# A change to a kernel

A Trainium2 kernel in raw Bass. Each change is traced through the code before it is run; then its result is given, and at the end why.

## The inputs

From the reference program:

~~~python
kernel_name = 'mk_adj_resnorm_d4_adj_r2_609c71'
~~~

The reference program's inputs, by name, type and shape:

~~~text
x: float32 [4096, 64]
adj: float32 [4096, 4096]
L0_gnn_W: float32 [2, 128, 64]
L1_gnn_W: float32 [64, 64]
L1_gnn_b: float32 [64]
L2_gnn_weight: float32 [4, 64, 64]
L3_gnn_W: float32 [64, 64]
L3_gnn_att_self: float32 [8, 8]
L3_gnn_att_neigh: float32 [8, 8]
L3_gnn_bias: float32 [8, 8]
~~~

## The kernel

This version passes the check below. Parts that the changes do not touch are left out, as marked.

~~~python
from contextlib import ExitStack
import concourse.bass as bass
from concourse import mybir
F32 = mybir.dt.float32
U32 = mybir.dt.uint32
I32 = mybir.dt.int32
ALU = mybir.AluOpType
ACT = mybir.ActivationFunctionType
X = mybir.AxisListType.X
P = 128
QUAD = 32
N, F = 4096, 64
H, D = 8, 8
BLOCKS = N // P
PANELS = 8
PB = BLOCKS // PANELS
PANEL = N // PANELS
QUARTERS = 4
TILE = PB * PANEL
TILES = 4
TURN_BANKS, MORE_BANKS = 3, 4
RING = 10
SLOTS = RING + TILES
SEGMENTS = PANELS
CUTS = 3
WIDE = 8
LAST_NORMS = [range(0, 8), range(8, 16), range(16, 24), range(24, 32)]
EPS = 1e-5
NEG = -1e10
HOP1, HOP2, PULL, COLUMN, BELOW, CHEB1, CHEB2, CHEB3 = range(8)
# ... lines 31 to 43 stand in the diff
        return [i] + list(range(i))
    if stage == CHEB3:
        return list(range(i, PANELS))
    return [i] + list(range(PANELS - 1, i, -1))
def is_fused(stage, i, k):
    return k < i if stage in (HOP1, CHEB2) else stage == CHEB1 and k > i
AGAIN = {0: (2, 3), 1: (2, 3), 2: (3,), 3: (3,)}
def is_early(i, k):
    return k // 2 not in AGAIN.get(i, ())
def is_again(i, k):
    return not is_early(i, k)
def is_turned(stage, i, k):
    return stage == HOP1 or stage == HOP2 and is_again(i, k)
def is_kept(stage, i, k):
# ... lines 58 to 83 stand in the diff
    return [k for k in (2 * c, 2 * c + 1) if k >= first]
def sequence():
    seq = squares(HOP1)
    for p, square in enumerate(HOP2_LIST):
# ... lines 88 to 96 stand in the diff
PULL_LIST = [s for s in SEQUENCE if s[0] in (PULL, COLUMN)]
PULL_NO = {s: n for n, s in enumerate(PULL_LIST)}
MULT_LIST = [s for s in SEQUENCE if s not in PULL_NO]
MULT_NO = {s: n for n, s in enumerate(MULT_LIST)}
TURN_LIST = [s for s in MULT_LIST if s[0] in (HOP1, HOP2) and is_turned(*s)]
TURN_NO = {s: n for n, s in enumerate(TURN_LIST)}
SCAN_NO = {s: n for n, s in enumerate(squares(HOP1))}
def last_scan(load):
    if len(load) == 4 and load[0] == HOP1:
        return max(SCAN_NO[HOP1, load[1], k] for k in (2 * load[2], 2 * load[2] + 1))
    return SCAN_NO.get(load)
def is_paired(stage, i, k):
    return stage == HOP1 and (i > 0 or k > 3) or stage == HOP2 and is_again(i, k)
HELD_TO = 5
def is_swapped(k, r):
# ... lines 112 to 123 stand in the diff
        return [load for r in pair(i + 1, c)
                for load in (halves(COLUMN, r, i // 2) if is_swapped(i, r) else [(BELOW, i, r)])]
    return [item]
# ... lines 127 to 166 stand in the diff
        for _ in range(PB):
            use = len(of)
            bank = use % (MORE_BANKS if square[0] == HOP1 else TURN_BANKS)
            of.append(bank)
            free.append(last.get(bank, -1) + 1)
            last[bank] = use
    return of, free
TURN_BANK, TURN_FREE = turn_banks()
def saves():
    count, of = [0] * TILES, {}
    for square in TURN_LIST:
        count[tile_slot(square)] += is_kept(*square)
        of[square] = count[tile_slot(square)]
    return of
SAVES = saves()
# ... lines 182 to 188 stand in the diff
        if stage not in (PULL, COLUMN, BELOW):
            to = far if is_far(stage, i, c) else near
            if (stage, i) not in to:
                to.append((stage, i))
    return {key: n for n, key in enumerate(near)}, {key: n for n, key in enumerate(far)}
NEAR_NO, FAR_NO = sum_order()
SENT = [s for s in SEQUENCE if s[0] == PULL]
SENT_NO = {s: n for n, s in enumerate(SENT)}
BROUGHT = [s for s in SEQUENCE if s[0] == BELOW]
BROUGHT_NO = {s: n for n, s in enumerate(BROUGHT)}
FIRST_BELOWS = len(belows(6) + belows(5) + belows(4))
LAST_OF = {}
for _square in MULT_LIST:
    LAST_OF[_square if _square[0] == BELOW else _square[:2] + (is_far(*_square),)] = MULT_NO[_square]
SUMS = [(stage, i) for stage in (HOP1, HOP2, CHEB1, CHEB2, CHEB3) for i in ROW_ORDER[stage]]
SUM_NO = {key: n for n, key in enumerate(SUMS)}
SUM_ROWS = {HOP1: "hop1", HOP2: "hop2", CHEB1: "t1", CHEB2: "t2", CHEB3: "f3"}
SUMMED_NO = {key: n for n, key in enumerate(s for s in SUMS if s[0] != CHEB3 or s[1])}
def bank_order():
    rows, flips = [], []
    for i in ROW_ORDER[HOP1]:
        flips.append(("x0", i))
# ... lines 211 to 217 stand in the diff
            flips.append(("x1", i))
    rows.append(("hop2", ROW_ORDER[HOP2][-1]))
    rows += [("pulled", k) for k in Y2_ORDER]
    for i in ROW_ORDER[CHEB1]:
        if i < PANELS - 1:
            rows.append(("t1", i + 1))
        flips.append(("y2", i))
    rows.append(("t1", 0))
    rows += [("t2", i) for i in ROW_ORDER[CHEB2]]
# ... lines 227 to 230 left out
    return {key: n for n, key in enumerate(rows)}, {key: n for n, key in enumerate(flips)}
ROWS_NO, FLIP_NO = bank_order()
CUT_PANELS = [(CHEB1, i) for i in (4, 3, 2, 1, 0)] + [(CHEB2, i) for i in range(2, PANELS)]
CUTS_WITH = {key: range(n * CUTS, min(BLOCKS, (n + 1) * CUTS)) for n, key in enumerate(CUT_PANELS)}
FLIP_YS = [key for key in FLIP_NO if key[0] == "y3"]
FLIP_STAGE = {"x0": HOP1, "x1": HOP2, "y2": CHEB1}
# ... lines 237 to 246 left out
def build(nc, x, adj, w_hop, w_gcn, b_gcn, w_cheb, w_gat, att_self, att_neigh, b_gat, out):
    ctx = ExitStack()
    with ctx:
# ... lines 250 to 260 left out
        shared = sb("shared", [P, QUARTERS, PANEL])
        low = sb("low", [P, PANELS, PANEL])
        below = sb("below", [P, QUARTERS, PANEL])
# ... lines 264 to 312 left out
        pe_near = ps("pe_near", [P, PANEL])
        pe_far = ps("pe_far", [P, PANEL])
# ... lines 315 to 327 left out
        multiplied = sem("multiplied")
        pulled = sem("pulled")
        halved = sem("halved")
        near_taken = sem("near_taken")
        far_taken = sem("far_taken")
# ... lines 333 to 380 left out
        def bank_of(item):
            if item[0] == PULL:
                return (pe_far, pe_more)[SENT_NO[item] % 2]
            if item[0] == COLUMN:
                return pe_turn[item[1] % 2]
            n = BROUGHT_NO[item]
            return (pe_near, pe_turn[2], pe_far, pe_more)[n if n < FIRST_BELOWS else n % 2]
        def turn_bank(use):
            return (pe_turn + [pe_more])[TURN_BANK[use]]
        def swap_bank(b):
            return (pe_far, pe_more, pe_turn[1], pe_turn[0])[b]
# ... lines 392 to 399 left out
            return pairs[:, :, 0, 0:2, :]
        def side(i):
            return slice(F * (i % 2), F * (i % 2) + F)
        def slot_of(s):
            return arena[:, s * TILE:(s + 1) * TILE].rearrange("p (m n) -> p m n", m=PB)
        def lying(square, m):
# ... lines 406 to 414 stand in the diff
        def half_of(stage, i):
            return half_sums[:, SUM_NO[stage, i] % 2, :]
        def sum_side(stage, i):
            if stage == CHEB1:
                return side(i)
            return slice(0, F) if stage == HOP1 else slice(F, P)
        def flip_side(stage, i):
            return slice(F, P) if sum_side(stage, i).start == 0 else slice(0, F)
        def unnormed_of(i):
            return second_hop[:, :, :] if ROW_ORDER[CHEB3].index(i) % 2 else spare[:, 0, :, :]
        def feats_bank(i):
            if i == ROW_ORDER[CHEB3][-1]:
                return pe_turn[0][:, :].rearrange("p (b n) -> p b n", b=PB)
            return pe_rows
        def flip_y_of(key):
            return flipped_y[:, FLIP_YS.index(key) % 2, :]
        def await_sums(eng, stage, i):
            n = SUM_NO[stage, i]
            if n >= 2:
                before, j = SUMS[n - 2]
                eng.wait_ge(rows_filled, ROWS_NO[SUM_ROWS[before], j] + 1)
        def await_flips(eng, key):
            n = FLIP_YS.index(key)
# ... lines 438 to 456 left out
        def _(sp):
            def await_slot(square):
                gone = AFTER[square]
                if gone is None:
                    return
                if gone[0] == "tile":
                    sp.wait_ge(multiplied, MULT_NO[gone[1]] + 1)
                    sp.wait_ge(stored[tile_slot(gone[1])], 16 * SAVES[gone[1]])
                    return
                user = LOAD_LAST[gone][1]
# ... lines 467 to 470 left out
                else:
                    sp.wait_ge(multiplied, MULT_NO[user] + 1)
                if last_scan(gone) is not None:
                    sp.wait_ge(scanned, last_scan(gone) + 1)
            def load(square):
                await_slot(square)
                if len(square) == 4:
                    _, i, c, half = square
                    rows, two = i * PANEL + half * (PANEL // 2), 2 * PANEL
                    sp.dma_start(arena[:, SLOT[square] * TILE:(SLOT[square] + 1) * TILE].rearrange("p (m n) -> p m n", m=PB // 2),
                                 adj[rows:rows + PANEL // 2, c * two:(c + 1) * two].rearrange("(m p) j -> p m j", p=P))\
                        .then_inc(loaded[SLOT[square]], 16)
                    return
                stage, i, k = square
                if stage == HOP1:
                    source = adj[i * PANEL:(i + 1) * PANEL, k * PANEL:(k + 1) * PANEL]
                else:
                    r, c = (k, i) if stage == BELOW else (i, k)
                    by = kept_by(r, c)
                    sp.wait_ge(stored[tile_slot(by)], 16 * SAVES[by])
                    sp.dma_start(slot_of(SLOT[square]).rearrange("p m n -> p (m n)"), turned_dram[r, c])\
                        .then_inc(loaded[SLOT[square]], 16)
                    return
                sp.dma_start(slot_of(SLOT[square]), source.rearrange("(m p) j -> p m j", p=P))\
                    .then_inc(loaded[SLOT[square]], 16)
            load(LOAD_LIST[0])
            for n, square in enumerate(LOAD_LIST[1:]):
                load(square)
                if n < PANELS:
                    sp.dma_start(rows_of(x0, n), rows_of(x_rows, n)).then_inc(x_loaded[n], 16)
            for n, i in enumerate(ROW_ORDER[CHEB3]):
# ... lines 502 to 527 left out
        def _(pool):
            for source, w, k in wb_loads:
                for half in range(2):
                    pool.dma_start(wb[F * half:F * half + F, w:w + k, F * half:F * half + F], source)\
# ... lines 532 to 534 left out
            for i, count in enumerate((heads_read, probs_ready, probs_turned, probs_copied)):
                pool.memset(lead[:, 2, i:i + 1], 0.0).then_inc(count, 1)
# ... lines 537 to 558 left out
        def _(pe):
            seen = set()
            passed = {"rows": 0, "flips": 0}
            def have(square):
                if square not in seen:
                    seen.add(square)
                    pe.wait_ge(loaded[SLOT[square]], 16 * LOADS[square])
            def turn(place):
# ... lines 567 to 570 left out
                for load in loads_of(square):
                    have(load)
                for b in range(PB):
                    use = PB * n + b
                    need(pe, evacuated, TURN_FREE[use])
                    for m in range(PB):
                        ins = pe.transpose(turn_bank(use)[:, m * P:(m + 1) * P],
                                           lying(square, m)[:, b * P:(b + 1) * P], ident[:, :])
# ... lines 579 to 585 stand in the diff
                stage, i, k = square
                both, far = is_fused(*square), is_far(*square)
                mates = [c for c in columns(stage, i) if is_far(stage, i, c) == far]
                first, last = k == mates[0], k == mates[-1]
                bank = pe_far if far else pe_near
                if first and far:
                    need(pe, far_taken, FAR_NO[stage, i])
                elif first:
                    need(pe, near_taken, NEAR_NO[stage, i])
                for b in range(PB):
# ... lines 596 to 598 left out
                    if both:
                        ins = pe.matmul(bank[:, :], vectors[:, k * PB + b, slot:slot + 2, :].rearrange("p a f -> p (a f)"),
                                        tile, start=(first and b == 0), stop=(last and b == PB - 1))
                    else:
                        ins = pe.matmul(bank[side(b), :], vectors[:, k * PB + b, slot, :], tile,
                                        start=(first and b < 2), stop=(last and b >= 2))
                ins.then_inc(multiplied, 1)
            def multiply_below(item):
                _, k, c = item
                held = pair(k + 1, c)
                n, bank = BROUGHT_NO[item], bank_of(item)
                if n == 0:
                    pe.wait_ge(near_taken, NEAR_NO[CHEB1, PANELS - 1])
# ... lines 612 to 614 left out
                for b in range(PB):
                    for r in held:
                        if is_swapped(k, r):
                            tile = lying((COLUMN, r, k), b)
                            pe.wait_ge(swapped_back, PB * SWAPS.index((k, r)) + b + 1)
                        else:
                            have((BELOW, k, r))
                            tile = slot_of(SLOT[BELOW, k, r])[:, b, :]
                        lone = len(held) == 1
                        ins = pe.matmul(bank[side(b if lone else r), :], vectors[:, k * PB + b, 0, :], tile,
                                        start=(b <= lone), stop=(b >= PB - 1 - lone))
                ins.then_inc(multiplied, 1)
# ... lines 627 to 629 left out
            def pull_row(i):
                pe.wait_ge(z_ready, ROW_ORDER[HOP2].index(i) + 1)
                for item in pulls(i):
                    n, bank = SENT_NO[item], bank_of(item)
                    if n == 0:
                        pe.wait_ge(far_taken, FAR_NO[CHEB1, PANELS - 2])
                        pe.wait_ge(evacuated, PB * PANELS * PANELS)
                    need(pe, sent_taken, n - 1)
                    for load in loads_of(item):
                        have(load)
                    for m in range(PB):
# ... lines 641 to 653 stand in the diff
                    for load in loads_of(item):
                        have(load)
# ... lines 656 to 662 stand in the diff
                passed["rows"] += 1
                need(pe, rows_taken, ROWS_NO[key])
            def next_flip(key):
                assert FLIP_NO[key] == passed["flips"], key
                passed["flips"] += 1
                need(pe, flip_taken, FLIP_NO[key])
            def flip(key, source, i):
                next_flip(key)
# ... lines 671 to 681 left out
            def hop1_rows(i):
# ... lines 683 to 686 left out
                pe.wait_ge(summed, SUMMED_NO[HOP1, i] + 1)
                project(F, [(sums_of(HOP1, i), stack[:, S_H1, :])])
            for i in ROW_ORDER[HOP1]:
                for at, k in enumerate(columns(HOP1, i)):
                    turn(MULT_NO[HOP1, i, k] + 1)
# ... lines 692 to 695 left out
                    multiply((HOP1, i, k), 0)
                    if at == 0:
                        flip(("x0", i), x0, i)
                    if at == 1 and i:
                        hop1_rows(i - 1)
            def hop2_rows(i):
                next_rows(("hop2", i))
                pe.wait_ge(flip_taken, FLIP_NO["x1", i] + 1)
                pe.wait_ge(summed, SUMMED_NO[HOP2, i] + 1)
                project(F, [(sums_of(HOP2, i), stack[:, S_H2, :])])
            for p, (_, i, k) in enumerate(HOP2_LIST):
                turn(MULT_NO[HOP2, i, k] + 1)
# ... lines 708 to 714 stand in the diff
                if k == columns(HOP2, i)[0]:
# ... lines 716 to 724 stand in the diff
                if k >= PANELS - 2:
                    pe.wait_ge(sent_taken, len(SENT))
                    project(F, [(pulled_acc[:, k // 2, :], weights)])
                else:
                    pe.wait_ge(pull_joined, QUARTERS - 1 - k // 2)
                    project(F, [(pulled_sums[:, k // 2, :], weights)])
            def below_rows(k, swaps=()):
                pe.wait_ge(y2_ready, Y2_ORDER.index(k) + 1)
                for at, item in enumerate(belows(k)):
                    multiply_below(item)
                    for n in swaps[at:at + 1]:
                        swap(n)
            def swap(n):
                k, r = SWAPS[n]
                for b in range(PB):
                    if n:
                        pe.wait_ge(swapped_back, PB * (n - 1) + b + 1)
                    elif b < 2:
                        pe.wait_ge(brought_taken, FIRST_BELOWS)
                    else:
                        pe.wait_ge(column_taken, QUARTERS - 1)
                    for m in range(PB):
                        ins = pe.transpose(swap_bank(b)[:, m * P:(m + 1) * P],
# ... lines 748 to 764 stand in the diff
            below_rows(4)
            swap(0)
            pulled_rows(1)
            below_rows(3, (1, 2))
            pulled_rows(0)
            below_rows(2, (3, 4, 5))
# ... lines 771 to 773 left out
            def t1_rows(i):
                next_rows(("t1", i))
                pe.wait_ge(flip_taken, FLIP_NO["y2", i] + 1)
                pe.wait_ge(summed, SUMMED_NO[CHEB1, i] + 1)
                project(P, [(sums_of(CHEB1, i), stack_wide[:, S_ODD if i % 2 else S_EVEN, :])])
            pe.wait_ge(brought_taken, len(BROUGHT))
            for i in ROW_ORDER[CHEB1]:
                for at, k in enumerate(columns(CHEB1, i)):
                    if k == i + 1:
                        pe.wait_ge(t1_ready, PANELS - k)
                    multiply((CHEB1, i, k), 0)
                    if at == 0:
# ... lines 786 to 796 left out
            for i in ROW_ORDER[CHEB2]:
                for at, k in enumerate(columns(CHEB2, i)):
# ... lines 799 to 801 left out
                    if at == 0 and i:
                        t2_rows(i - 1)
            def filter3(i):
                next_rows(("f3", i))
                if i:
                    pe.wait_ge(summed, SUMMED_NO[CHEB3, i] + 1)
                if is_far(CHEB3, i, i):
                    pe.wait_ge(far_taken, FAR_NO[CHEB3, i] + 1)
                else:
                    pe.wait_ge(near_taken, NEAR_NO[CHEB3, i] + 1)
                project(F, [(sums_of(CHEB3, i), stack[:, S_C3, :])])
# ... lines 813 to 819 left out
            def feats_of(i):
                if i == ROW_ORDER[CHEB3][-1]:
# ... lines 822 to 831 left out
            for p in CHEB3_STEPS:
                if p < len(CHEB3_LIST):
# ... lines 834 to 836 left out
                    multiply((CHEB3, i, k), 2)
# ... lines 838 to 847 left out
            with pe.If(one == 0):
# ... lines 849 to 853 left out
                for g in range(2):
                    with pe.Fori(0, BLOCKS) as b:
                        pe.wait_ge(heads_read, b + (g * BLOCKS + 1))
                        for h in range(4):
                            first = 4 * BLOCKS * g + h
                            pe.wait_ge(probs_ready, b * 4 + (first + 2))
                            for c in range(9):
                                if c < 8:
                                    if c >= 2:
                                        pe.wait_ge(probs_copied, b * 32 + (8 * first + c))
                                    else:
                                        pe.wait_ge(probs_copied, b * 32 + (8 * first + 1))
# ... lines 866 to 869 left out
                                if c >= 1:
                                    pe.wait_ge(probs_copied, b * 32 + (8 * first + c + 1))
                                    for t in range(4):
                                        j = 4 * (c - 1) + t
                                        head = (4 * g + h) * D
                                        ins = pe.matmul(pe_near[:, h * D:(h + 1) * D],
# ... lines 876 to 881 left out
        def _(act):
            act.wait_ge(consts_ready, P // QUAD)
            act.activation(neg_max[:, 0:1], ident[:, 0:1], ACT.Copy)
            def save(n):
                square = TURN_LIST[n]
                if is_kept(*square):
                    _, i, k = square
                    act.wait_ge(evacuated, PB * n + PB)
                    act.dma_start(turned_dram[i, k], tile_of(square).rearrange("p b n -> p (b n)"))\
                        .then_inc(stored[tile_slot(square)], 16)
            def evacuate(place):
                square = MULT_LIST[place]
                if square not in TURN_NO:
                    return
                n = TURN_NO[square]
                if n >= TILES:
# ... lines 898 to 910 stand in the diff
                await_sums(act, stage, i)
                act.activation(sums_of(stage, i), pe_near[:, :], ACT.Copy).then_inc(near_taken, 1)
            def take_third(i):
                far = is_far(CHEB3, i, i)
                half = slice(0, F) if i else slice(0, P)
                act.wait_ge(multiplied, LAST_OF[CHEB3, i, far] + 1)
                await_sums(act, CHEB3, i)
# ... lines 918 to 929 stand in the diff
                act.wait_ge(multiplied, LAST_OF[stage, i, False] + 1)
                await_sums(act, stage, i)
                act.activation(sums_of(stage, i)[half, :], pe_near[half, :], ACT.Copy).then_inc(halved, 1)
            def take_flip(name, i):
                stage = FLIP_STAGE[name]
                half = flip_side(stage, i)
                act.wait_ge(flip_filled, FLIP_NO[name, i] + 1)
                await_sums(act, stage, i)
                act.activation(sums_of(stage, i)[half, :], pe_flip[0:F, :], ACT.Copy).then_inc(flip_taken, 1)
            def take_rows(key, to, function):
                act.wait_ge(rows_filled, ROWS_NO[key] + 1)
                act.activation(to, pe_rows[:, :, 0:F], function).then_inc(rows_taken, 1)
            evacuate(0)
            for i in ROW_ORDER[HOP1]:
                for at, k in enumerate(columns(HOP1, i)):
                    evacuate(MULT_NO[HOP1, i, k] + 1)
                    if at == 0:
                        take_flip("x0", i)
                    if k == [c for c in columns(HOP1, i) if c >= i][-1]:
                        take_halves(HOP1, i)
                    if at == 1 and i:
                        take_rows(("hop1", i - 1), rows_of(x1, i - 1), ACT.Tanh)
# ... lines 952 to 963 stand in the diff
                if k == columns(HOP2, i)[0]:
                    take_flip("x1", i)
                if p == HOP2_END[i]:
                    take_halves(HOP2, i)
                if MULT_LIST[MULT_NO[HOP2, i, k]] == TURN_LIST[-1]:
                    save(len(TURN_LIST) - 1)
            tanh_hop2(ROW_ORDER[HOP2][-1])
            def take_column(c):
                act.wait_ge(pulled, PULL_NO[column_pulls(c)[-1]] + 1)
                act.activation(pulled_sums[:, c, :], pe_turn[c % 2][:, :], ACT.Copy).then_inc(column_taken, 1)
            for c in (2, 1, 0):
                take_column(c)
            for n, (k, r) in enumerate(SWAPS):
                act.wait_ge(swapped, PB * (n + 1))
                for b in range(PB):
                    act.activation(lying((COLUMN, r, k), b), swap_bank(b)[:, :], ACT.Copy).then_inc(swapped_back, 1)
            for i in ROW_ORDER[CHEB1]:
                take_side(CHEB1, i)
                take_flip("y2", i)
            act.wait_ge(centered, 1)
            act.activation(gat_w[:, :, :].rearrange("p h w -> p (h w)"), pe_turn[0][:, 0:2 * (F + 2 * H)], ACT.Copy)\
                .then_inc(center_taken, 1)
            for i in ROW_ORDER[CHEB2]:
                take_near(CHEB2, i)
            for p in CHEB3_STEPS:
                for j in cheb3_due(p, 0):
                    take_third(j)
                for j in cheb3_due(p, Y3_AFTER):
                    key = ("y3", j)
                    act.wait_ge(flip_filled, FLIP_NO[key] + 1)
                    await_flips(act, key)
                    act.activation(flip_y_of(key), pe_flip[:, 0:PANEL // 2], ACT.Copy).then_inc(flip_taken, 1)
            act.wait_ge(verdict_ready, 1)
            one = act.value_load(onehot[0:1, 0:1], min_val=0, max_val=1)
            with act.If(one == 0):
                for g in range(2):
                    with act.Fori(0, BLOCKS) as b:
                        for h in range(4):
                            first = 4 * BLOCKS * g + h
                            act.wait_ge(scores_ready, b * 4 + first + 1)
                            act.wait_ge(probs_turned, b * 32 + (8 * first + 1))
                            act.activation(probs(), scores(), ACT.Exp, bias=neg_max[:, h:h + 1],
                                           accum_out=weight_sum[:, h:h + 1]).then_inc(probs_ready, 1)
                            for c in range(8):
                                act.wait_ge(probs_turned, b * 32 + (8 * first + c + 2))
                                act.activation(low[:, c % TILES, :], pe_turn[c % 2][:, :], ACT.Copy)\
# ... lines 1010 to 1012 left out
        def _(dve):
            links = {"before": 0, "here": 0}
# ... lines 1015 to 1019 left out
            def join():
                count = links["before"] + links["here"]
                if loop:
                    var, start, per = loop[0]
                    count = var * per + (count - start * per)
                dve.wait_ge(vec, count)
# ... lines 1026 to 1028 left out
            def enter(var, start, per):
                links["before"] += links["here"]
                links["here"] = 0
                loop.append((var, start, per))
            def leave(turns):
                per = loop.pop()[2]
                assert links["here"] == per, f"a turn of the loop has {links['here']} links, not {per}"
                links["before"] += per * turns
# ... lines 1037 to 1043 left out
            def wide(a, count):
                return a.unsqueeze(2).to_broadcast([P, count, F])
            def for_all(i, count):
                return per_row[:, i, :].unsqueeze(1).to_broadcast([P, count, F])
            def work_of(count, room=spare):
                return room[:, 0, 0:count, :]
            def norm(count, to, room=spare):
                work, square = work_of(count, room), room[:, 1, 0:count, :]
                total = rowsum[:, 0:count]
                link(dve.tensor_reduce(total, work, X, ALU.add))
                link(dve.scalar_tensor_tensor(work, wide(total, count), -1.0 / F, work, ALU.mult, ALU.add))
                link(dve.tensor_tensor(square, work, work, ALU.mult))
                link(dve.tensor_reduce(total, square, X, ALU.add))
                v = root_x[:, 0:count]
                link(dve.tensor_scalar(v, total, 1.0 / F, EPS, ALU.mult, ALU.add))
                inverse_root(root_y[:, 0:count], v, root_t[:, 0:count])
                scale = wide(root_y[:, 0:count], count)
# ... lines 1061 to 1063 left out
            def scan(square):
                _, i, k = square
                for load in loads_of(square):
                    dve.wait_ge(loaded[SLOT[load]], 16 * LOADS[load])
# ... lines 1068 to 1095 left out
            for half in range(2):
                dve.memset(wb[F * half:F * half + F, 0:10, F - F * half:2 * F - F * half], 0.0)\
                    .then_inc(weights_zeroed, 1)
            def stack_weights():
# ... lines 1100 to 1112 left out
                for h in range(2):
                    half = side(h)
                    weights = wb[half, W_GAT, half]
                    mark(dve.tensor_copy(gat_w[half, h, 0:F], weights))
                    for s in range(2):
                        mark(dve.tensor_tensor(spare[half, 0, s, :], weights, per_row[half, 1 + s, :], ALU.mult))
                join()
                for h in range(2):
                    half = side(h)
                    link(dve.tensor_reduce(gat_w[half, h, F:F + 2 * H].rearrange("p (s h) -> p s h", s=2),
                                           spare[half, 0, 0:2, :].rearrange("p s (h d) -> p s h d", h=H), X, ALU.add))
                link(dve.memset(center[:, :], 0.0))
                for h in range(2):
                    mark(dve.memset(center[side(h), side(h)], -1.0 / F))
                join()
                dve.tensor_tensor(center[:, :], center[:, :], ident[:, :], ALU.add).then_inc(stack_ready, 1)
            def add_halves(stage, i):
# ... lines 1130 to 1136 stand in the diff
                    dve.wait_ge(far_taken, FAR_NO[HOP1, i] + 1)
                    ins = dve.tensor_tensor(to, to, low[half, i, :], ALU.add)
                ins.then_inc(summed, 1)
            for square in squares(HOP1):
                scan(square)
                if SCAN_NO[square] == 0:
                    stack_weights()
                    dve.wait_ge(consts_zeroed, 3)
                if square[2] == columns(HOP1, square[1])[1] and square[1]:
                    add_halves(HOP1, square[1] - 1)
                    name_cuts(square[1] - 1)
            add_halves(HOP1, PANELS - 1)
            def find_degrees():
                dve.wait_ge(evacuated, PB * TURN_NO[squares(HOP1)[-1]] + PB)
# ... lines 1151 to 1156 left out
            def norm_hop2(i):
                n = ROW_ORDER[HOP2].index(i)
# ... lines 1159 to 1166 left out
            def add_pulled(i):
                for item in pulls(i):
# ... lines 1169 to 1173 left out
            for p in range(len(HOP2_LIST)):
                for i in hop2_due(p, "rows"):
                    if i not in EARLY_SUMS.values():
                        add_halves(HOP2, i)
                    if i in EARLY_SUMS:
                        add_halves(HOP2, EARLY_SUMS[i])
# ... lines 1180 to 1184 left out
            last = ROW_ORDER[HOP2][-1]
            add_halves(HOP2, last)
            for i in late_pulls():
                add_pulled(i)
            norm_hop2(last)
            add_pulled(last)
            def join_pulled(c):
                dve.wait_ge(column_taken, QUARTERS - 1 - c)
# ... lines 1193 to 1195 left out
            def norm_pulled(k):
                dve.wait_ge(rows_filled, ROWS_NO["pulled", k] + 1)
                need(dve, y2_ready, Y2_ORDER.index(k))
# ... lines 1199 to 1204 left out
            def add_below(k):
                for item in belows(k):
                    dve.wait_ge(multiplied, LAST_OF[item] + 1)
                    need(dve, brought_taken, BROUGHT_NO[item])
                    lone = len(pair(k + 1, item[2])) == 1
                    half = slice(F if lone else 0, P)
                    to = below[half, item[2], :]
                    if lone:
                        link(dve.tensor_tensor(to, bank_of(item)[0:F, :], to, ALU.add))
                    dve.tensor_tensor(to, bank_of(item)[half, :], to, ALU.add).then_inc(brought_taken, 1)
# ... lines 1215 to 1254 left out
            def add_side(i):
                half, other = sum_side(CHEB1, i), flip_side(CHEB1, i)
                to = sums_of(CHEB1, i)[half, :]
                dve.wait_ge(halved, SUM_NO[CHEB1, i] + 1)
                dve.tensor_tensor(to, pe_near[other, :], to, ALU.add).then_inc(near_taken, 1)
                dve.wait_ge(near_taken, NEAR_NO[CHEB1, i] + 1)
                if i:
                    ins = dve.tensor_tensor(to, to, below[half, i // 2, :], ALU.add)
# ... lines 1263 to 1266 left out
            def add_low(i):
                dve.wait_ge(near_taken, NEAR_NO[CHEB2, i] + 1)
                to = sums_of(CHEB2, i)[F:P, :]
                return dve.tensor_tensor(to, to, low[F:P, i, :], ALU.add)
            def add_far(stage, i):
                dve.wait_ge(near_taken, NEAR_NO[stage, i] + 1)
                dve.wait_ge(multiplied, LAST_OF[stage, i, True] + 1)
                to = sums_of(stage, i)[sum_side(stage, i) if stage == CHEB1 else slice(0, F), :]
                dve.tensor_tensor(to, pe_far[0:F, :], to, ALU.add).then_inc(summed, 1)
                dve.tensor_copy(low[F:P, i, :], pe_far[F:P, :]).then_inc(far_taken, 1)
            for i in ROW_ORDER[CHEB1]:
# ... lines 1278 to 1280 left out
                read_cuts(CHEB1, i)
                if i < PANELS - 1:
                    add_far(CHEB1, i)
# ... lines 1284 to 1291 left out
            for i in ROW_ORDER[CHEB2]:
# ... lines 1293 to 1301 left out
            def norm_filtered(i):
                n = ROW_ORDER[CHEB3].index(i)
                dve.wait_ge(rows_filled, ROWS_NO["f3", i] + 1)
                dve.wait_ge(rows_taken, ROWS_NO["t2", i] + 1)
                if n >= 2:
                    dve.wait_ge(flip_filled, FLIP_NO["y3", ROW_ORDER[CHEB3][n - 2]] + 1)
# ... lines 1308 to 1324 left out
            def sum_third(i):
                far = is_far(CHEB3, i, i)
                dve.wait_ge(multiplied, LAST_OF[CHEB3, i, far] + 1)
                await_sums(dve, CHEB3, i)
                dve.tensor_tensor(sums_of(CHEB3, i)[F:P, :], (pe_far if far else pe_near)[F:P, :], low[F:P, i, :], ALU.add)\
# ... lines 1330 to 1350 left out
            dve.wait_ge(rows_taken, ROWS_NO["feats", ROW_ORDER[CHEB3][-1]] + 1)
            scale_y3(ROW_ORDER[CHEB3][-1])
# ... lines 1353 to 1363 left out
            def last_norm(n):
# ... lines 1365 to 1367 left out
                rows, count = slice(blocks[0], blocks[-1] + 1), len(blocks)
                work = work_of(count, wide_spare)
                link(dve.tensor_tensor(work, attended[:, rows, :], for_all(3, count), ALU.add))
                link(dve.scalar_tensor_tensor(two_by_two(work), two_by_two(work), 0.0, y3_of(rows), ALU.max, ALU.add))
                norm(count, normed_out[:, rows, :], wide_spare).then_inc(out_ready, 1)
            taken = links["before"] + links["here"]
# ... lines 1374 to 1378 left out
            with dve.Else():
# ... lines 1380 to 1383 left out
                for g in range(2):
                    dve.wait_ge(neigh_loaded, 64 * (g + 1))
                    with dve.Fori(0, BLOCKS) as b:
# ... lines 1387 to 1390 left out
                        for h in range(4):
                            head = 4 * g + h
                            first = 4 * BLOCKS * g + h
                            dve.wait_ge(probs_ready, b * 4 + (first + 1))
# ... lines 1395 to 1431 left out
~~~

## The check

Each version is built for the chip and then run in the instruction-level simulator with its race detector on. The run must end, and the outputs must be finite and agree with the reference within bounds. A version can fail by a data race, a semaphore race, a deadlock, NaN or inf, wrong values, a read of memory that it has not written, or a refusal by the build. The simulator fills memory that was never written with NaN and refuses most reads of bytes that still belong to an earlier tile.

## Change 1, to the kernel above

~~~diff
--- before.py
+++ after.py
@@ -31,13 +31,15 @@
 W_H1A, W_H1X, W_H2A, W_H2X, W_GCN, W_C0, W_C1, W_C2, W_C3, W_GAT = range(10)
 S_H1, S_H2, S_ONE, S_C3 = range(4)
 S_EVEN, S_ODD, S_C2 = range(3)
-ROW_ORDER = {HOP1: range(PANELS), HOP2: (0, 7, 1, 6, 2, 5, 3, 4), CHEB1: range(PANELS - 1, -1, -1),
+ROW_ORDER = {HOP1: range(PANELS), HOP2: (7, 4, 0, 5, 1, 6, 2, 3), CHEB1: range(PANELS - 1, -1, -1),
              CHEB2: range(PANELS), CHEB3: (1, 7, 0, 6, 5, 2, 4, 3)}
 def columns(stage, i):
     if stage == HOP1:
         if i % 2 == 0:
             return list(range(i, PANELS)) + list(range(i))
         return list(range(i + 1, PANELS)) + list(range(i - 1)) + [i, i - 1]
+    if stage == HOP2 and i == 4:
+        return list(range(i, PANELS))
     if stage == HOP2:
         return sorted(range(PANELS - 1, i - 1, -1), key=lambda k: is_again(i, k))
     if stage == CHEB2:
@@ -58,26 +60,27 @@
     return k < i or is_early(i, k) if stage == HOP1 else not is_early(i, k)
 def squares(stage):
     return [(stage, i, k) for i in ROW_ORDER[stage] for k in columns(stage, i)]
-HOP2_LIST = squares(HOP2)
+HOP2_LIST = squares(HOP2)[1:PANELS - 4] + squares(HOP2)[:1] + squares(HOP2)[PANELS - 4:]
+LAST_ROWS_AT = 1
 HOP2_END = {i: max(p for p, s in enumerate(HOP2_LIST) if s[1] == i) for i in range(PANELS)}
 ROWS_AFTER = 2
-PULL_AFTER = {0: 7, 7: 7, 1: 6, 6: 7, 2: 6, 5: 7, 3: 6}
+PULL_AFTER = {7: 4, 4: 7, 0: 7, 5: 7, 1: 6, 6: 7, 2: 7}
 CHEB3_LIST = squares(CHEB3)
 CHEB3_END = {i: max(p for p, s in enumerate(CHEB3_LIST) if s[1] == i) for i in range(PANELS)}
 Y3_AFTER, FEATS_AFTER = 5, 6
 def hop2_due(p, what):
     after = {i: ROWS_AFTER for i in PULL_AFTER} if what == "rows" else PULL_AFTER
     return [i for i in ROW_ORDER[HOP2][:-1] if HOP2_END[i] + after[i] == p]
-EARLY_SUMS = {0: 7, 1: 6}
+EARLY_SUMS = {7: 4, 1: 6}
 def late_pulls():
     return [i for i in ROW_ORDER[HOP2][:-1] if HOP2_END[i] + PULL_AFTER[i] >= len(HOP2_LIST)]
 def cheb3_due(p, after):
     return [i for i in ROW_ORDER[CHEB3] if CHEB3_END[i] + after == p]
 CHEB3_STEPS = range(len(CHEB3_LIST) + FEATS_AFTER)
 def pulls(i):
-    return [(PULL, i, c) for c in range(QUARTERS - 1, i // 2 - 1, -1)]
+    return [(PULL, i, c) for c in range(QUARTERS - 1, (i // 2 if i < PANELS - 1 else 0) - 1, -1)]
 def column_pulls(c):
-    return [(COLUMN, c, r) for r in range(PANELS - 1, 2 * c + 1, -1)]
+    return [(COLUMN, c, r) for r in range(PANELS - 2, 2 * c + 1, -1)]
 def belows(k):
     return [(BELOW, k, c) for c in range((k + 1) // 2, QUARTERS)]
 def pair(first, c):
@@ -88,9 +91,10 @@
         seq.append(square)
         for i in hop2_due(p, "pull"):
             seq += pulls(i)
+    seq += column_pulls(2)
     for i in late_pulls():
         seq += pulls(i)
-    seq += column_pulls(2) + column_pulls(1)[:-1] + pulls(ROW_ORDER[HOP2][-1]) + column_pulls(1)[-1:]
+    seq += column_pulls(1) + pulls(ROW_ORDER[HOP2][-1])
     seq += column_pulls(0) + belows(6) + belows(5) + belows(4) + belows(3) + belows(2) + belows(1) + belows(0)
     return seq + squares(CHEB1) + squares(CHEB2) + CHEB3_LIST
 SEQUENCE = sequence()
@@ -112,12 +116,15 @@
     return k < 2 and 1 < r < HELD_TO
 SWAPS = [(k, r) for k in (1, 0) for r in range(2, HELD_TO)]
 Y2_ORDER = (6, 5, 4, 3, 2, 1, 0, 7)
+SAME = (PANELS - 1, PANELS - 1)
 def loads_of(item):
     stage, i, c = item
     if is_paired(*item):
         return halves(HOP1 if stage == HOP1 else PULL, i, c // 2)
     if stage == PULL:
-        return halves(PULL, i, c)
+        return halves(HOP1 if i == PANELS - 1 else PULL, i, c)
+    if item == (HOP2,) + SAME:
+        return []
     if stage == COLUMN:
         return halves(COLUMN, c, i)
     if stage == BELOW:
@@ -127,40 +134,57 @@
 def halves(stage, i, c):
     return [(stage, i, c, half) for half in range(2)]
 def load_times():
-    first, last, before = {}, {}, -1
+    first, last, turn_at, before = {}, {}, {}, -1
     for place, item in enumerate(SEQUENCE):
         at = place
         if item in TURN_NO:
-            at = before - 0.5
+            at = turn_at[item] = before - 0.5
         if item not in PULL_NO:
             before = place
         for square in loads_of(item):
             first.setdefault(square, at)
             if square not in last or last[square][0] < at:
                 last[square] = at, item
-    return first, last
-LOAD_FIRST, LOAD_LAST = load_times()
+    return first, last, turn_at
+LOAD_FIRST, LOAD_LAST, TURN_AT = load_times()
 LOAD_LIST = sorted(LOAD_FIRST, key=lambda s: LOAD_FIRST[s])
 def tile_slot(square):
     return TURN_NO[square] % TILES
 def places():
-    slot, count, after = {}, {}, {}
+    slot, count, after, held = {}, {}, {}, {}
     holder = [None] * SLOTS
     loads = [0] * SLOTS
     gone = [-2] * RING + [None] * TILES
+    between, next_turn = {}, {}
     for square in TURN_LIST:
-        holder[RING + tile_slot(square)] = ("tile", square)
-        gone[RING + tile_slot(square)] = SEQUENCE.index(square)
+        t = tile_slot(square)
+        holder[RING + t] = ("tile", square)
+        gone[RING + t] = SEQUENCE.index(square)
+        if square[0] == HOP1:
+            between[t] = gone[RING + t], ("tile", square)
+        else:
+            next_turn.setdefault(t, square)
+    t = tile_slot((HOP1,) + SAME)
+    held[next_turn[t]] = (HOP2,) + SAME
+    del between[t]
     for square in LOAD_LIST:
         slots = range(SLOTS if square[0] >= COLUMN else RING)
         s = min(slots, key=lambda s: gone[s])
+        if square[0] == HOP2:
+            t = min(between, key=lambda t: between[t][0])
+            if between[t][0] < gone[s] and LOAD_LAST[square][0] < TURN_AT[next_turn[t]]:
+                loads[RING + t] += 1
+                slot[square], count[square], after[square] = RING + t, loads[RING + t], between[t][1]
+                between[t] = LOAD_LAST[square][0], square
+                held[next_turn[t]] = square
+                continue
         assert gone[s] < LOAD_FIRST[square], square
         loads[s] += 1
         slot[square], count[square], after[square] = s, loads[s], holder[s]
         holder[s] = square
         gone[s] = LOAD_LAST[square][0]
-    return slot, count, after
-SLOT, LOADS, AFTER = places()
+    return slot, count, after, held
+SLOT, LOADS, AFTER, HELD = places()
 def turn_banks():
     of, free, last = [], [], {}
     for square in TURN_LIST:
@@ -182,7 +206,7 @@
 def kept_by(i, k):
     return (HOP1, i, k) if is_kept(HOP1, i, k) else (HOP2, i, k)
 def is_far(stage, i, k):
-    return is_fused(stage, i, k) or stage == CHEB3 and ROW_ORDER[CHEB3].index(i) % 2 == 1
+    return is_fused(stage, i, k) or stage == HOP2 and i == 4 or stage == CHEB3 and ROW_ORDER[CHEB3].index(i) % 2 == 1
 def sum_order():
     near, far = [], []
     for stage, i, c in SEQUENCE:
@@ -211,7 +235,7 @@
         if i:
             rows.append(("hop1", i - 1))
     for p, (_, i, k) in enumerate(HOP2_LIST):
-        if p == 0:
+        if p == LAST_ROWS_AT:
             rows.append(("hop1", PANELS - 1))
         rows += [("hop2", i) for i in hop2_due(p, "rows")]
         if k == columns(HOP2, i)[0]:
@@ -406,9 +430,13 @@
             stage, i, k = square
             if (stage, i, k) in SLOT:
                 return slot_of(SLOT[square])[:, m, :]
+            if stage == PULL and i == PANELS - 1:
+                stage = HOP1
             start = SLOT[PULL if stage == HOP2 else stage, i, k // 2, m // 2] * TILE + (2 * (m % 2) + k % 2) * PANEL
             return arena[:, start:start + PANEL]
         def tile_of(square):
+            if square == (HOP2,) + SAME:
+                square = (HOP1,) + SAME
             return slot_of(RING + tile_slot(square) if square in TURN_NO else SLOT[square])
         def sums_of(stage, i):
             return sums[:, SUM_NO[stage, i] % 2, :]
@@ -579,7 +607,8 @@
                     ins.then_inc(turned, 1)
             def await_tile(square, b):
                 if square not in TURN_NO:
-                    have(square)
+                    for load in loads_of(square):
+                        have(load)
                 else:
                     pe.wait_ge(evacuated, PB * TURN_NO[square] + b + 1)
             def multiply(square, slot):
@@ -641,13 +670,13 @@
                         for k in pair(0, item[2]):
                             ins = pe.matmul(bank[side(k), :], z[:, i * PB + m, :], lying((PULL, i, k), m),
                                             start=(m == 0), stop=(m == PB - 1))
-                        if m == 0 and item == pulls(i)[-1]:
+                        if m == 0 and item[2] == i // 2:
                             own_rows(i, bank)
                     ins.then_inc(pulled, 1)
             def pull_column(items):
                 for item in items:
                     _, c, r = item
-                    if r == PANELS - 1:
+                    if r == PANELS - 2:
                         pe.wait_ge(evacuated, PB * len(TURN_LIST))
                         if c == 0:
                             pe.wait_ge(column_taken, 1)
@@ -656,7 +685,7 @@
                     for m in range(PB):
                         for k in pair(0, c):
                             ins = pe.matmul(bank_of(item)[side(k), :], z[:, r * PB + m, :], lying((COLUMN, r, k), m),
-                                            start=(r == PANELS - 1 and m == 0), stop=(r == 2 * c + 2 and m == PB - 1))
+                                            start=(r == PANELS - 2 and m == 0), stop=(r == 2 * c + 2 and m == PB - 1))
                     ins.then_inc(pulled, 1)
             def next_rows(key):
                 assert ROWS_NO[key] == passed["rows"], key
@@ -708,7 +737,7 @@
                 if k == PANELS - 1 and i == ROW_ORDER[HOP2][0]:
                     pe.wait_ge(rows_taken, ROWS_NO["hop1", PANELS - 1] + 1)
                 multiply((HOP2, i, k), 1)
-                if p == 0:
+                if p == LAST_ROWS_AT:
                     hop1_rows(PANELS - 1)
                 for j in hop2_due(p, "rows"):
                     hop2_rows(j)
@@ -716,9 +745,6 @@
                     flip(("x1", i), x1, i)
                 for j in hop2_due(p, "pull"):
                     pull_row(j)
-            for j in late_pulls():
-                pull_row(j)
-            hop2_rows(ROW_ORDER[HOP2][-1])
             def pulled_rows(k):
                 next_rows(("pulled", k))
                 weights = wb[:, W_GCN, F * (k % 2):F * (k % 2) + F]
@@ -748,17 +774,20 @@
                                            lying((COLUMN, r, k), m)[:, b * P:(b + 1) * P], ident[:, :])
                     ins.then_inc(swapped, 1)
             pull_column(column_pulls(2))
-            pull_column(column_pulls(1)[:-1])
+            hop2_rows(ROW_ORDER[HOP2][-1])
+            for j in late_pulls():
+                pull_row(j)
+            pull_column(column_pulls(1))
             pull_row(ROW_ORDER[HOP2][-1])
-            pull_column(column_pulls(1)[-1:])
+            pull_column(column_pulls(0)[:1])
             pulled_rows(6)
-            pull_column(column_pulls(0)[:1])
+            pull_column(column_pulls(0)[1:2])
             pulled_rows(5)
-            pull_column(column_pulls(0)[1:3])
+            pull_column(column_pulls(0)[2:3])
             pulled_rows(4)
-            pull_column(column_pulls(0)[3:5])
+            pull_column(column_pulls(0)[3:4])
             pulled_rows(3)
-            pull_column(column_pulls(0)[5:])
+            pull_column(column_pulls(0)[4:])
             below_rows(6)
             below_rows(5)
             pulled_rows(2)
@@ -898,13 +927,15 @@
                     before = TURN_LIST[n - TILES]
                     act.wait_ge(multiplied, MULT_NO[before] + 1)
                     need(act, stored[tile_slot(square)], 16 * SAVES[before])
+                    if square in HELD:
+                        act.wait_ge(multiplied, MULT_NO[HELD[square]] + 1)
                 for b in range(PB):
                     use = PB * n + b
                     act.wait_ge(turned, use + 1)
                     total = deg_part[:, square[1], square[2] * PB + b:square[2] * PB + b + 1]
                     act.activation(tile_of(square)[:, b, :], turn_bank(use)[:, :], ACT.Copy,
                                    accum_out=total if square[0] == HOP1 else None).then_inc(evacuated, 1)
-                    if b == 1 and n:
+                    if b == 1 and n and n != PANELS * PANELS:
                         save(n - 1)
             def take_near(stage, i):
                 act.wait_ge(multiplied, LAST_OF[stage, i, False] + 1)
@@ -918,12 +949,16 @@
                 act.activation(sums_of(CHEB3, i)[half, :], (pe_far if far else pe_near)[half, :], ACT.Copy)\
                     .then_inc(far_taken if far else near_taken, 1)
             def take_halves(stage, i):
-                half = sum_side(stage, i)
-                act.wait_ge(multiplied, LAST_OF[stage, i, False] + 1)
+                half, far = sum_side(stage, i), is_far(stage, i, i)
+                act.wait_ge(multiplied, LAST_OF[stage, i, far] + 1)
                 await_sums(act, stage, i)
                 other = flip_side(stage, i)
-                act.activation(half_of(stage, i), pe_near[:, :], ACT.Copy).then_inc(near_taken, 1)
-                act.wait_ge(near_taken, NEAR_NO[stage, i] + 1)
+                if far:
+                    act.activation(half_of(stage, i), pe_far[:, :], ACT.Copy).then_inc(far_taken, 1)
+                    act.wait_ge(far_taken, FAR_NO[stage, i] + 1)
+                else:
+                    act.activation(half_of(stage, i), pe_near[:, :], ACT.Copy).then_inc(near_taken, 1)
+                    act.wait_ge(near_taken, NEAR_NO[stage, i] + 1)
                 act.activation(sums_of(stage, i)[half, :], half_of(stage, i)[other, :], ACT.Copy).then_inc(halved, 1)
             def take_side(stage, i):
                 half = sum_side(stage, i)
@@ -952,12 +987,13 @@
                 if i:
                     act.wait_ge(multiplied, LAST_OF[HOP1, i, True] + 1)
                     act.activation(low[:, i, :], pe_far[:, :], ACT.Copy).then_inc(far_taken, 1)
+            save(PANELS * PANELS - 1)
             def tanh_hop2(i):
                 need(act, hop_taken, ROW_ORDER[HOP2].index(i))
                 take_rows(("hop2", i), second_hop[:, :, :], ACT.Tanh)
             for p, (_, i, k) in enumerate(HOP2_LIST):
                 evacuate(MULT_NO[HOP2, i, k] + 1)
-                if p == 0:
+                if p == LAST_ROWS_AT:
                     take_rows(("hop1", PANELS - 1), rows_of(x1, PANELS - 1), ACT.Tanh)
                 for j in hop2_due(p, "rows"):
                     tanh_hop2(j)
@@ -1130,7 +1166,10 @@
                 half = sum_side(stage, i)
                 to = sums_of(stage, i)[half, :]
                 dve.wait_ge(halved, SUM_NO[stage, i] + 1)
-                dve.wait_ge(near_taken, NEAR_NO[stage, i] + 1)
+                if is_far(stage, i, i):
+                    dve.wait_ge(far_taken, FAR_NO[stage, i] + 1)
+                else:
+                    dve.wait_ge(near_taken, NEAR_NO[stage, i] + 1)
                 ins = dve.tensor_tensor(to, to, half_of(stage, i)[half, :], ALU.add)
                 if i:
                     link(ins)
~~~

### Trace

1. Hunks in order.
- ROW_ORDER[HOP2] becomes 7,4,0,5,1,6,2,3, and row 4 gets ascending columns.
- HOP2_LIST is spliced. LAST_ROWS_AT, PULL_AFTER, EARLY_SUMS, pulls, column_pulls and the pull order of `sequence` change.
- loads_of lets row 7's pulls use HOP1 loads and gives (HOP2,7,7) no load.
- load_times adds TURN_AT. `places` lends tile slots between turns and returns HELD.
- is_far puts (HOP2,4) in pe_far. bank_order moves hop1 row 7.
- lying and tile_of are aliased; await_tile loops over loads.
- own_rows, pull_column and the PE tail order change.
- ACT gets the HELD wait, a moved save(63) and take_halves on pe_far. DVE add_halves waits on far_taken.

2. List by hand. squares(HOP2) starts (7,7),(4,4),(4,5),(4,6),(4,7). The splice `[1:4] + [:1] + [4:]` gives p0..p4 = (4,4),(4,5),(4,6),(7,7),(4,7). Then row 0 has p5-12 in columns 3,2,1,0,7,6,5,4, row 5 has 13-15, row 1 16-22, row 6 23-24, row 2 25-30, row 3 31-35. Nothing is lost: 36 squares. Pulls fall at 7:p7, 4:p11, 0:p19, 5:p22, 1:p28, 6:p31, and 2:37, so late_pulls is [2].

3. Is x1 row 7 ready for (7,7)? hop1_rows(7) runs after the multiply at p=1, ACT takes it at p=1, and PE at p=3 meets `i == ROW_ORDER[HOP2][0]` and k=7, so it waits on rows_taken. (4,7) at p=4 and flip ("x1",7) at p=3 come after that wait.

4. Could ACT block at p=0? take_flip("x1",4) has SUM_NO 9 and waits for rows_filled of SUMS[7], hop1 row 7. PE fills that at p=1. PE needs far_taken 7 for (4,4), given by ACT after HOP1 row 7, and summed for HOP1 row 7, whose halves ACT took earlier. Neither needs ACT beyond p=0. No cycle forms. (HOP2,7) has SUM_NO 8 and waits on hop1 row 6, already past.

5. Interleaved groups: row 4 goes to pe_far with first k=4, last k=7; row 7 to pe_near alone. The Trainium skill's PSUM page says a first matmul clears bits only in its own bank and quadrants, so (7,7) inside row 4's group does no harm. NEAR_NO[HOP2,7] is 8, row 0 is 9; FAR_NO[HOP2,4] is 7. ACT's take_halves(7) at p=3, then take_halves(4) at p=4, match those numbers and `halved` 9, 10. DVE at p=5 does rows 7 then 4 through EARLY_SUMS, matching SUMMED_NO.

6. Other sums parity. Flip 0 at p=5 needs hop2 row 7 filled: PE calls hop2_rows(7) at p=5 before the flip. Flip 5 (p13) needs row 4 (p6); flip 1 (p16) row 0 (p14); flip 6 (p23) row 5 (p17); flip 2 (p25) row 1 (p24); flip 3 (p31) row 6 (p26). EARLY_SUMS[1]=6 at p=24: ACT does tanh_hop2(1), then take_halves(6), while hop2_rows(1) needs only summed for row 1, which DVE gives first. All order forward.

7. Is pe_far free for the first pull? n==0 waits `far_taken >= FAR_NO[CHEB1, 6]` = 8, which includes row 4's take. It also waits for all 256 HOP1 evacuations, so pe_more is free.

8. Row 7 pulls: c = 3..0, each with k = 2c, 2c+1, so every column gets row 7. column_pulls drop r=7: c=2 has [6], c=1 has [6,5,4], c=0 has [6,5,4,3,2]. start is r=6, stop is r=2c+2; for c=2 one item carries both. PE slices of column 0 are [:1],[1:2],[2:3],[3:4],[4:], five items. The contributions partition the matrix exactly. own_rows fires at c = i//2 = 3 for row 7; its body is left out, as is add_pulled's initialisation. Row 7, now first, covers all four c as row 0 did.

9. Does column 2 read z row 6 too soon, since it now precedes the late pull? pull_row(6) at p=31 waited z_ready ≥ 6 on PE. Column 1 needs rows 6,5,4, all waited; column 0 follows pull_row(2) and pull_row(3). PULL_NO follows the same order as the PE calls: column 2, row 2, column 1, row 3, column 0.

10. (HOP2,7,7) reads the tile of (HOP1,7,7), TURN_NO 62, slot 2. PE already waited its evacuation when multiplying it in HOP1. The next writer is TURN 66, (0,5); HELD[(0,5)] = (HOP2,7,7), and ACT waits `multiplied, MULT_NO[HELD[square]] + 1`. p=3 lies well before.

11. Lent slots. between starts t0:60, t1:61, t3:63. Row 7's eight halves hold the ring to places 72..75; two other slots free at 53.5.
- (4,4) and (4,5) take those two. (4,6): ring minimum 64, between 60, so t0. (4,7): t1 at 61. (0,3): t3 at 63.
- (0,2) and (0,1) return to the ring at 64 and 65. (0,0) tests t0 with last use 76 against TURN_AT 75.5 and is refused, so the ring slot gone at 70 serves.

The lending branch has no assert against LOAD_FIRST, so is a value too late? The lent values 60, 61, 63 precede 66, 68, 69.

12. Who orders those writes? SP waits multiplied and `stored` for the old tile, PE waits loaded, and ACT's evacuation waits multiplied of the borrower. (0,3)'s slot t3 held tile 63, whose save was formerly issued inside evacuation 64. If it stayed there, SP could hang; the new `save(PANELS * PANELS - 1)` comes before the HOP2 loop, and `n != PANELS * PANELS` avoids a second one. evacuate at HOP1's last square gives (4,4), not turned, so 63 is already evacuated.

13. Held HOP1 row 7 loads: `lying` maps PULL row 7 to HOP1 keys, and loads_of agrees. LOAD_LAST becomes the pull at 72..75, so SP reuses them only after it; last_scan is waited as well. The branch for `pulled` is in left-out lines.

14. DVE tail: add_halves(3), add_pulled(2), norm 3, add_pulled(3). PE: column 2, hop2_rows(3), pull 2, column 1, pull 3. hop2_rows(3) needs only the first DVE step; ACT does tanh 3, then take_column(2). Column 0 waits column_taken ≥ 1, which follows. Progress holds.

15. New operands: ACT reads pe_far into half_sums, legal for ScalarE, and nobody else touches pe_far before far_taken. DVE then waits the matching far_taken.

16. Weighing: no printed line yields a fault. The riskiest access is the DMA of HOP2 squares into tile slots, closed by the `stored` and `multiplied` waits in await_slot and the HELD wait in evacuate. Residual doubt lies in left-out lines such as add_pulled's body and in ring asserts later in HOP2. The forecast is a pass.

Verdict before the run: it passes the check (chance of passing: 82 in 100).

### Result

The version passed the check. It also gave the right result on a Trainium2 chip.

## Why change 1 passed

A near version deadlocked:

~~~text
DeadlockException: Deadlock detected!
simulate(): machine quiescent with 34 timeline(s) still parked — deadlock:
  core 0 I-250: parked on SemWait { wait: SyncWait { sync_type: semaphore, id: 117, ant_name: Some("stored3"), wait_mode: sem_ge_imm, wait_value: Some(208), wait_reg: None }, receive_overhead_ns: 0 }
  core 0 I-3058: parked on SemWait { wait: SyncWait { sync_type: semaphore, id: 113, ant_name: Some("loaded13"), wait_mode: sem_ge_imm, wait_value: Some(16), wait_reg: None }, receive_overhead_ns: 29 }
[cut]
~~~

From that version to this one:

~~~diff
--- before.py
+++ after.py
@@ -936,5 +936,5 @@
                     act.activation(tile_of(square)[:, b, :], turn_bank(use)[:, :], ACT.Copy,
                                    accum_out=total if square[0] == HOP1 else None).then_inc(evacuated, 1)
-                    if b == 1 and n:
+                    if b == 1 and n and n != PANELS * PANELS:
                         save(n - 1)
             def take_near(stage, i):
@@ -988,4 +988,5 @@
                     act.wait_ge(multiplied, LAST_OF[HOP1, i, True] + 1)
                     act.activation(low[:, i, :], pe_far[:, :], ACT.Copy).then_inc(far_taken, 1)
+            save(PANELS * PANELS - 1)
             def tanh_hop2(i):
                 need(act, hop_taken, ROW_ORDER[HOP2].index(i))
~~~

The easiest place to break is the lending of tile slots in `places`. By count, (HOP2,0,3) borrows tile slot 3, which is arena slot 13. It last held turn 63, the kept square (HOP1,7,6). Before that load, SP waits `stored[tile_slot(gone[1])]` for turn 63's save.

In the near version only `if b == 1 and n: save(n - 1)` issued that save, inside the evacuation of turn 64, (0,7). PE starts that turn only at p=8, after multiplying (0,3) at p=5. The circle is: SP waits for the save, ACT reaches the save only after turn 64, and PE reaches turn 64 only after the load into slot 13.

The message fits: one wait is `stored3` at 208, 13 saves of 16, and another is `loaded13` at 16, the slot's first load. Matching these to SP and PE is likely, as the message names no engine.

Here `save(PANELS * PANELS - 1)` stands before the HOP2 loop, and `n != PANELS * PANELS` keeps it from being issued twice. Its own wait, `evacuated` at 256, is met by work that ACT has already issued. The rule comes from the code's waits: a save must not be issued behind work that needs the slot it frees. The other direction, ACT overwriting a borrower, is closed by the `HELD` wait; no run shows its absence (not run).

The trace in hindsight. The forecast was right. Step 12 decided it: it names (0,3) in t3, tile 63, the save formerly inside evacuation 64, and the SP hang that the near version then showed. Step 11's lent slots recount correctly: t0 at 60, t1 at 61, t3 at 63, with (0,0) refused by 76 against 75.5. One detail of step 11 is false: (0,0) does not get the ring slot gone at 70. The two halves that turn (0,7) needs are first used at 75.5, so they stand before (0,0), first used at 76, in `LOAD_LIST` and take the slots gone at 70 and 71. (0,0) then takes one gone at 72, which still precedes 76, so the verdict does not change. Steps 8, 13 and 16 left doubts on unprinted lines, such as `add_pulled` and the branch in `await_slot`. The pass settles that they raise no fault in the simulated run, and the separate chip run gave the right result.

To carry over. When loads borrow slots between two uses as tiles, check that the save which frees each slot is issued before any work that depends on the borrowing load, and that the next tile write waits for the borrower's last read.
